# Reordering the last two experts on the tensor and scalar engines, and processing the last expert's hidden activations in two halves

A Trainium2 kernel in raw Bass, reviewed for correctness before it was run.

## The reference

~~~python
import numpy as np
import jax
import jax.numpy as jnp
def _softmax(x, axis=-1):
    return jax.nn.softmax(x, axis=axis)
def _gelu(x):
    return jax.nn.gelu(x, approximate=True)
def _silu(x):
    return jax.nn.silu(x)
def _sigmoid(x):
    return jax.nn.sigmoid(x)
def _layernorm(x, axis=-1, eps=1e-05):
    m = jnp.mean(x, axis=axis, keepdims=True)
    v = jnp.var(x, axis=axis, keepdims=True)
    return (x - m) / jnp.sqrt(v + eps)
def _scatter_add(tgt, idx, src, axis=0):
    return tgt.at[idx].add(src)
def _segment_sum(src, seg, n):
    return jax.ops.segment_sum(src, seg, n)
kernel_name = 'mk_prb_d1_jaxref_r2_dfc1ee'
def setup_inputs(seed: int=0):
    np.random.seed(seed)
    _w = jnp.asarray
    def _L0_attn_setup():
        import jax, jax.numpy as jnp
        import numpy as np
        import math
        NUM_RFS = 512
        DIM = 512
        OUT_DIM = 512
        B, S = (4, 1024)
        def _rfs(xw, ab, AB, gs):
            dot_products = jnp.einsum('...d,rd->...r', xw, ab[:, None] * gs)
            correction = (0.5 * jnp.sum(xw * xw, axis=-1))[..., None] * (ab * ab)
            return 1.0 / math.sqrt(NUM_RFS) * AB * jnp.exp(dot_products - correction)
        key = jax.random.key(seed)
        k1, k2, k3, k4 = jax.random.split(key, 4)
        x = jax.random.normal(k1, (B, S, DIM), dtype=jnp.float32) * 0.03
        input_weights = jax.random.normal(k2, (OUT_DIM, DIM), dtype=jnp.float32) * 0.03
        xis = jax.random.uniform(k3, (NUM_RFS,), dtype=jnp.float32) * 0.5
        proj_matrix = jax.random.normal(k4, (NUM_RFS, DIM), dtype=jnp.float32)
        return {'x': x, 'input_weights': input_weights, 'xis': xis, 'proj_matrix': proj_matrix}
    _L0_attn_in = _L0_attn_setup()
    def _L0_ffn_setup():
        import jax, jax.numpy as jnp
        import numpy as np
        B, S, H = (2, 256, 512)
        E, I = (64, 256)
        K = 8
        G, TG = (8, 4)
        SCALE = 2.5
        T = B * S
        CAP = 256
        def _moe_forward(x, router_w, gate_w, up_w, down_w, shared_gate_w, shared_up_w, shared_down_w):
            b, s, h = x.shape
            tokens = x.reshape(-1, h)
            t = tokens.shape[0]
            logits = tokens @ router_w
            scores = jax.nn.sigmoid(logits)
            eg = E // G
            group_scores = scores.reshape(t, G, eg).max(axis=-1)
            _, sel_groups = jax.lax.top_k(group_scores, TG)
            group_mask = jnp.zeros((t, G), bool).at[jnp.arange(t)[:, None], sel_groups].set(True)
            expert_mask = jnp.repeat(group_mask, eg, axis=1)
            masked_scores = jnp.where(expert_mask, scores, 0.0)
            topk_w, topk_idx = jax.lax.top_k(masked_scores, K)
            topk_w = topk_w / jnp.clip(topk_w.sum(-1, keepdims=True), 1e-09)
            topk_w = topk_w * SCALE
            flat_e = topk_idx.reshape(-1)
            onehot = jax.nn.one_hot(flat_e, E, dtype=jnp.int32)
            prior = jnp.cumsum(onehot, axis=0) - onehot
            pos = jnp.take_along_axis(prior, flat_e[:, None], axis=1)[:, 0]
            valid = (pos < CAP).astype(tokens.dtype)
            pos_c = jnp.minimum(pos, CAP - 1)
            tidx = jnp.repeat(jnp.arange(t), K)
            dispatch = jnp.zeros((E, CAP, h), tokens.dtype)
            dispatch = dispatch.at[flat_e, pos_c].add(tokens[tidx] * valid[:, None])
            g = jnp.einsum('ech,ehi->eci', dispatch, gate_w)
            u = jnp.einsum('ech,ehi->eci', dispatch, up_w)
            expert_out = jnp.einsum('eci,eih->ech', jax.nn.silu(g) * u, down_w)
            gathered = expert_out[flat_e, pos_c]
            contrib = gathered * (topk_w.reshape(-1) * valid)[:, None]
            output = jnp.zeros((t, h), tokens.dtype).at[tidx].add(contrib)
            sg = jax.nn.silu(tokens @ shared_gate_w) * (tokens @ shared_up_w)
            output = output + sg @ shared_down_w
            return output.reshape(b, s, h)
        key = jax.random.key(seed)
        ks = jax.random.split(key, 9)
        s_h = 1.0 / np.sqrt(H)
        s_i = 1.0 / np.sqrt(I)
        return {'x': jax.random.normal(ks[0], (B, S, H), jnp.float32), 'router_w': jax.random.normal(ks[1], (H, E), jnp.float32) * s_h, 'gate_w': jax.random.normal(ks[2], (E, H, I), jnp.float32) * s_h, 'up_w': jax.random.normal(ks[3], (E, H, I), jnp.float32) * s_h, 'down_w': jax.random.normal(ks[4], (E, I, H), jnp.float32) * s_i, 'shared_gate_w': jax.random.normal(ks[5], (H, I), jnp.float32) * s_h, 'shared_up_w': jax.random.normal(ks[6], (H, I), jnp.float32) * s_h, 'shared_down_w': jax.random.normal(ks[7], (I, H), jnp.float32) * s_i}
    _L0_ffn_in = _L0_ffn_setup()
    _d = {'L0_attn_x': _L0_attn_in['x'], 'L0_attn_input_weights': _L0_attn_in['input_weights'], 'L0_attn_xis': _L0_attn_in['xis'], 'L0_attn_proj_matrix': _L0_attn_in['proj_matrix'], 'L0_ffn_router_w': _L0_ffn_in['router_w'], 'L0_ffn_gate_w': _L0_ffn_in['gate_w'], 'L0_ffn_up_w': _L0_ffn_in['up_w'], 'L0_ffn_down_w': _L0_ffn_in['down_w'], 'L0_ffn_shared_gate_w': _L0_ffn_in['shared_gate_w'], 'L0_ffn_shared_up_w': _L0_ffn_in['shared_up_w'], 'L0_ffn_shared_down_w': _L0_ffn_in['shared_down_w']}
    _x0 = _d['L0_attn_x']
    _d['L0_attn_x'] = jax.random.normal(jax.random.fold_in(jax.random.key(seed), 1), (4, 2048, 512), dtype=_x0.dtype)
    del _x0
    return _d
def reference(L0_attn_x, L0_attn_input_weights, L0_attn_xis, L0_attn_proj_matrix, L0_ffn_router_w, L0_ffn_gate_w, L0_ffn_up_w, L0_ffn_down_w, L0_ffn_shared_gate_w, L0_ffn_shared_up_w, L0_ffn_shared_down_w):
    def _L0_attn_ref(x, input_weights, xis, proj_matrix):
        import jax, jax.numpy as jnp
        import numpy as np
        import math
        NUM_RFS = 512
        DIM = 512
        OUT_DIM = 512
        B, S = (4, 1024)
        def _rfs(xw, ab, AB, gs):
            dot_products = jnp.einsum('...d,rd->...r', xw, ab[:, None] * gs)
            correction = (0.5 * jnp.sum(xw * xw, axis=-1))[..., None] * (ab * ab)
            return 1.0 / math.sqrt(NUM_RFS) * AB * jnp.exp(dot_products - correction)
        ab = xis
        AB = jnp.exp(xis)
        weights = _rfs(input_weights, ab, AB, proj_matrix)
        feats = _rfs(x, ab, AB, proj_matrix)
        return jnp.einsum('bsr,or->bso', feats, weights)
    def _L0_ffn_ref(x, router_w, gate_w, up_w, down_w, shared_gate_w, shared_up_w, shared_down_w):
        import jax, jax.numpy as jnp
        import numpy as np
        B, S, H = (2, 256, 512)
        E, I = (64, 256)
        K = 8
        G, TG = (8, 4)
        SCALE = 2.5
        T = B * S
        CAP = 256
        def _moe_forward(x, router_w, gate_w, up_w, down_w, shared_gate_w, shared_up_w, shared_down_w):
            b, s, h = x.shape
            tokens = x.reshape(-1, h)
            t = tokens.shape[0]
            logits = tokens @ router_w
            scores = jax.nn.sigmoid(logits)
            eg = E // G
            group_scores = scores.reshape(t, G, eg).max(axis=-1)
            _, sel_groups = jax.lax.top_k(group_scores, TG)
            group_mask = jnp.zeros((t, G), bool).at[jnp.arange(t)[:, None], sel_groups].set(True)
            expert_mask = jnp.repeat(group_mask, eg, axis=1)
            masked_scores = jnp.where(expert_mask, scores, 0.0)
            topk_w, topk_idx = jax.lax.top_k(masked_scores, K)
            topk_w = topk_w / jnp.clip(topk_w.sum(-1, keepdims=True), 1e-09)
            topk_w = topk_w * SCALE
            flat_e = topk_idx.reshape(-1)
            onehot = jax.nn.one_hot(flat_e, E, dtype=jnp.int32)
            prior = jnp.cumsum(onehot, axis=0) - onehot
            pos = jnp.take_along_axis(prior, flat_e[:, None], axis=1)[:, 0]
            valid = (pos < CAP).astype(tokens.dtype)
            pos_c = jnp.minimum(pos, CAP - 1)
            tidx = jnp.repeat(jnp.arange(t), K)
            dispatch = jnp.zeros((E, CAP, h), tokens.dtype)
            dispatch = dispatch.at[flat_e, pos_c].add(tokens[tidx] * valid[:, None])
            g = jnp.einsum('ech,ehi->eci', dispatch, gate_w)
            u = jnp.einsum('ech,ehi->eci', dispatch, up_w)
            expert_out = jnp.einsum('eci,eih->ech', jax.nn.silu(g) * u, down_w)
            gathered = expert_out[flat_e, pos_c]
            contrib = gathered * (topk_w.reshape(-1) * valid)[:, None]
            output = jnp.zeros((t, h), tokens.dtype).at[tidx].add(contrib)
            sg = jax.nn.silu(tokens @ shared_gate_w) * (tokens @ shared_up_w)
            output = output + sg @ shared_down_w
            return output.reshape(b, s, h)
        return _moe_forward(x, router_w, gate_w, up_w, down_w, shared_gate_w, shared_up_w, shared_down_w)
    x = L0_attn_x
    xn = _layernorm(x, axis=-1)
    x = x + _L0_attn_ref(xn, L0_attn_input_weights, L0_attn_xis, L0_attn_proj_matrix) + _L0_ffn_ref(xn, L0_ffn_router_w, L0_ffn_gate_w, L0_ffn_up_w, L0_ffn_down_w, L0_ffn_shared_gate_w, L0_ffn_shared_up_w, L0_ffn_shared_down_w)
    return x
_drawn_inputs = setup_inputs
def setup_inputs(seed=0):
    import zlib
    import numpy as np
    out = dict(_drawn_inputs(seed))
    spreads = {}
    factors = {'L0_ffn_router_w': 2.97,
     'L0_ffn_gate_w': 2.981,
     'L0_ffn_up_w': 2.79,
     'L0_ffn_down_w': 2.794}
    for name, (base, spread) in spreads.items():
        noise = np.random.default_rng([zlib.crc32(name.encode()), seed]).standard_normal(out[name].shape)
        drawn = base * np.exp(spread * noise) if base else spread * noise
        out[name] = jnp.asarray(drawn.astype(out[name].dtype))
    for name, factor in factors.items():
        out[name] = (out[name] * factor).astype(out[name].dtype)
    return out
~~~

## The kernel before

This version passed the check below.

Parts that the change does not touch are left out, as marked.

~~~python
from contextlib import ExitStack
import concourse.bass as bass
from concourse import mybir
ALU = mybir.AluOpType
ACT = mybir.ActivationFunctionType
F32 = mybir.dt.float32
F32R = mybir.dt.float32r
BF16 = mybir.dt.bfloat16
I32 = mybir.dt.int32
U32 = mybir.dt.uint32
AX_X = mybir.AxisListType.X
P = 128
H = 512
HB = H // P
TOKENS = 8192
GROUP = 512
J = GROUP // P
GROUPS = TOKENS // GROUP
E = 64
EG = 8
RG = E // EG
TOP_GROUPS = 4
K = 8
CAP = 256
CB = CAP // P
I = 256
IB = I // P
SCALE = 2.5
EPS = 1e-5
RSQRT_SEED = 0x5F3759DF
SLOTS = E * CAP
SPARE = CAP
SQ = 32
STD = 3
XN_STD = 32 * STD
XN_QUAD = 16 * (HB + P // SQ)
ROW = H + E
GU = 2 * HB * I
DN = IB * H
BLOCKS = TOKENS // P
CHUNK = 4
CHUNKS = E // CHUNK
E_COLS = slice(48, 48 + CAP)
WARM = 26
# ... lines 45 to 55 left out
def four(i, k):
    return Turn(i + k // 2, k % 2, 1 - k // 2)
def at_least(eng, sem, value):
    if not (isinstance(value, int) and value <= 0):
        eng.wait_ge(sem, value)
def build(nc, x, iw, xis, proj, router_w, gate_w, up_w, down_w, sgate_w, sup_w, sdown_w, out):
    with ExitStack() as ctx:
        def sb(name, shape, dt=F32):
            return ctx.enter_context(nc.sbuf_tensor(name, shape, dt))
        def ps(name, shape):
            return ctx.enter_context(nc.psum_tensor(name, shape, F32))
        def sem(name):
            return ctx.enter_context(nc.semaphore(name))
        rows = nc.dram_tensor("rows", [TOKENS + SPARE, ROW], F32).ap()
        counts_d = nc.dram_tensor("counts_d", [E, 1 + BLOCKS, P], BF16).ap()
# ... lines 71 to 284 left out
        def _(sp):
# ... lines 286 to 441 left out
            def refill(e):
# ... lines 443 to 447 left out
                sp.wait_ge(edn_hi_made, e.n - 1)
                sp.wait_ge(edn_lo_made, e.n - 1)
                load_down(b, down_w[e.n])
            sp.wait_ge(edn_lo_made, 1)
            load_down(0, down_w[2])
            refill(turn(3))
# ... lines 454 to 461 left out
        def _(act):
            copy = ACT.Copy
            def features(s, r, hi, scale=None, psum=pmm):
                act.wait_ge(dot_done, HB * s + r + 1)
                at_least(act, feat_lo_made, HB * s + r - 1)
                act.activation(feat[:, r % 2], psum[r % len(psum)], ACT.Exp, scale=ab[:, r:r + 1]).then_inc(exp_done, 1)
                act.wait_ge(exp_done, HB * s + r + 1)
                if scale is None:
                    act.activation(hi[:, r, :], feat[:, r % 2], copy).then_inc(feat_hi_made, 1)
                else:
                    act.activation(hi[:, r, :], feat[:, r % 2], copy, scale=scale).then_inc(feat_hi_made, 1)
            def hidden(g, i):
                act.wait_ge(gate_done, IB * g.n + i + 1)
                at_least(act, hid_made, IB * g.n + i)
                act.activation(gate_t[:], pmm[0], ACT.Tanh, scale=0.5).then_inc(tanh_done, 1)
            def hidden_hi(g, i):
                act.wait_ge(hid_made, IB * g.n + i + 1)
                act.activation(shid_hi[:, i, :], hid[:], copy).then_inc(hid_hi_made, 1)
            def copy_logits(g):
                act.wait_ge(logits_t_done, g.n + 1)
                at_least(act, chosen_made, g.n)
                act.activation(logits_t, plog, copy).then_inc(logits_t_made, 1)
            def exp_logits(g):
                act.wait_ge(logits_summed, g.n + 1)
                act.activation(expn[:], expn[:], ACT.Exp, scale=-1.0).then_inc(expn_made, 1)
            def hi_half(n, half, dst, psum=ptr):
                act.wait_ge(turned, 2 * n + half + 1)
                act.activation(dst[:, 2 * half:2 * half + 2, :], psum[:], copy).then_inc(xt_hi_made, 1)
            def hi_quad(g, half):
                act.wait_ge(quad_turned, 2 * (g.n - STD) + half + 1)
                act.wait_ge(up_done, IB * (g.n - 1))
                at = slice(2 * half, 2 * half + 2)
                act.activation(xt_hi[g.b][:, at, :], xt_whole[:, at, :], copy).then_inc(xt_hi_made, 1)
            def sum_signs(n):
                for q in range(2):
# ... lines 497 to 503 left out
            def shared_hi(m):
                at = slice(m * GU // 2, (m + 1) * GU // 2)
                act.wait_ge(shared_less_made, m + 1)
                act.activation(sgu_hi[:, at], raw[0][:, at], copy).then_inc(shared_hi_made, 1)
            def first_group(g):
                nxt = g.next()
# ... lines 510 to 513 left out
                act.wait_ge(dn_loaded[0], 16)
                act.activation(sdn_hi[:], raw[0][:, GU:], copy).then_inc(shared_hi_made, 1)
                hidden(g, 0)
                hi_half(nxt.n + 2, 0, xt_hi[nxt.b])
# ... lines 518 to 523 left out
            def second_group(g):
# ... lines 525 to 534 left out
                exp_logits(nxt)
            def gate_up_hi(e, parts=(0, 1)):
                for m in parts:
                    at = slice(m * HB, (m + 1) * HB)
                    act.wait_ge(gu_loaded[e.b][m], 16 * (e.i + 1))
                    act.activation(egu_hi[e.b].rearrange("p (a i q) -> p a i q", i=IB, q=P)[:, at],
                                   egu_raw[e.b][:, at], copy).then_inc(egu_hi_made[m], 1)
            def group(g, last=False):
                nxt = g.next()
                for r in range(HB):
# ... lines 545 to 560 left out
                if last:
                    act.wait_ge(up_done, IB * GROUPS)
                    gate_up_hi(turn(1))
                    sum_signs(1)
# ... lines 565 to 574 left out
            def plain_sum(r):
                act.activation(square[:] if r % 2 == 0 else gate_t[:], iw_raw[:, r, 1:], copy,
                               accum_out=iw_sums[:, 1, r:r + 1]).then_inc(iw_norm_made, 1)
                act.wait_ge(iw_norm_made, HB + r)
# ... lines 579 to 588 left out
            act.wait_ge(less_turned, 1)
            act.activation(less_row[:], ppos[0:6, :], copy).then_inc(less_row_made, 1)
            act.wait_ge(router_less_made, 1)
            act.activation(router[:, :, 0:E], router_raw, copy).then_inc(router_hi_made, 1)
            act.wait_ge(iw_sums_turned, 1)
            act.activation(iw_row[:], ppos[0:6, :], copy).then_inc(iw_row_made, 1)
            for half in range(2):
                hi_half(2, half, xt_hi[0], (ptr, plp)[half])
            shared_hi(0)
            act.wait_ge(ab2_made, 1)
            features(0, 0, wt_hi, scale=ab2[:, 0:1], psum=pdot)
            shared_hi(1)
            features(0, 1, wt_hi, scale=ab2[:, 1:2], psum=pdot)
            copy_logits(turn(0))
            features(0, 2, wt_hi, scale=ab2[:, 2:3], psum=pdot)
            features(0, 3, wt_hi, scale=ab2[:, 3:4], psum=pdot)
            first_group(turn(0))
            second_group(turn(1))
            with act.Fori(1, GROUPS // 2 - 1) as i:
                for b in range(2):
                    group(Turn(i, b))
            group(turn(GROUPS - 2))
            group(turn(GROUPS - 1), last=True)
            def down_hi(e):
                act.wait_ge(dn_loaded[e.b], 16 * (e.i + (2 if e.b == 0 else 1)))
                act.activation(edn_hi[e.b], raw[e.b][:, GU:], copy).then_inc(edn_hi_made, 1)
            def e_turned_hi(e):
                act.wait_ge(e_turned, e.n + 1)
                act.activation(xt_hi[e.b][:, :, E_COLS], ptr_e, copy).then_inc(e_xt_hi_made, 1)
            def e_silu(e):
                act.wait_ge(e_gate_done, e.n + 1)
                at_least(act, e_hid_made, e.n)
                act.activation(gate_t[:], pmm[0], ACT.Silu).then_inc(silu_done, 1)
            def e_hidden_hi(e):
                act.wait_ge(e_hid_made, e.n + 1)
                act.activation(hid_hi[:, e.b].rearrange("p a b -> p (a b)"), hid[:], copy).then_inc(
                    e_hid_hi_made, 1)
            def e_out(e):
                act.wait_ge(slot_w_made, e.n + 1)
                at_least(act, added, 16 * CB * (e.n - 1))
                for c in range(CB):
                    act.wait_ge(down_done, CB * e.n + c + 1)
                    act.activation(outs[e.b][:, c], pout[c], copy, scale=slot_w[e.q][:, c:c + 1]).then_inc(
                        e_out_made, 1)
            def stage(e, next_rows=True, next_weights=True, out_prev=True, look=None):
                if next_rows:
                    e_turned_hi(e.next())
                if next_weights:
                    gate_up_hi(e.next())
                e_silu(e)
                down_hi(e)
                e_hidden_hi(e)
                if out_prev:
                    e_out(e.prev())
                if look is not None:
                    sum_signs(look)
            e_turned_hi(turn(0))
            stage(turn(0), next_weights=False, out_prev=False)
            for b in range(2):
                act.wait_ge(out_stored[b], 16 * GROUPS)
            stage(turn(1))
            with act.Fori(0, CHUNKS - 2) as m:
                for k in range(CHUNK):
                    stage(four(2 * m + 1, k), look=m + 2 if k == 1 else None)
            for n in range(E - 6, E - 1):
                stage(turn(n))
            stage(turn(E - 1), next_rows=False, next_weights=False)
            e_out(turn(E - 1))
        @block.vector
        def _(dve):
            steps = [0]
            def step(ins, base=0, apart=False):
                ins.then_inc(vec_step, 1)
                steps[0] += 1
                dve.wait_ge(vec_step, base + steps[0])
                if apart:
                    dve.memset(wait_carrier[:], 0.0)
            def split(values, rounded, three, lo, made):
                step(dve.tensor_copy(rounded[:], values[:]))
                at = three[:].rearrange("p c t k -> p t c k")
                for k in range(3):
                    if k != lo:
                        dve.tensor_copy(at[:, :, :, k], rounded[:].bitcast(F32))
                dve.tensor_tensor(at[:, :, :, lo], values[:], rounded[:].bitcast(F32), ALU.subtract).then_inc(made, 1)
            def less_first(dst, source, first):
                return dve.tensor_tensor(dst, source, first, ALU.subtract)
            def lo_half(n, half, hi, lo, psum=ptr):
                dve.wait_ge(xt_hi_made, 2 * n + half + 1)
                at = slice(2 * half, 2 * half + 2)
                dve.tensor_tensor(lo[:, at, :], psum[:], hi[:, at, :].bitcast(F32), ALU.subtract).then_inc(
                    xt_lo_made, 1)
            def turn_quad(g, half):
                dve.wait_ge(quad_loaded, 16 * HB * (g.n - STD + 1))
                at_least(dve, xt_hi_made, 2 * (g.n - 1 + 2) + 2)
                at = slice(2 * half, 2 * half + 2)
                dve.transpose(xt_whole[:, at, :].rearrange("p c (k i) -> p c k i", i=SQ),
                              quad_blocks[:, at]).then_inc(quad_turned, 1)
            def lo_quad(g, half):
                dve.wait_ge(xt_hi_made, 2 * (g.n + 2) + half + 1)
                at = slice(2 * half, 2 * half + 2)
                dve.tensor_tensor(xt_lo[g.b][:, at, :], xt_whole[:, at, :], xt_hi[g.b][:, at, :].bitcast(F32),
                                  ALU.subtract).then_inc(xt_lo_made, 1)
            def features_lo(s, r, hi, lo, scale=1.0):
                dve.wait_ge(feat_hi_made, HB * s + r + 1)
                if isinstance(scale, float):
                    ins = dve.tensor_tensor(lo[:, r, :], feat[:, r % 2], hi[:, r, :].bitcast(F32), ALU.subtract)
                else:
                    ins = dve.scalar_tensor_tensor(out=lo[:, r, :], in0=feat[:, r % 2], scalar=scale,
                                                   in1=hi[:, r, :].bitcast(F32), op0=ALU.mult,
                                                   op1=ALU.subtract)
                ins.then_inc(feat_lo_made, 1)
            def moments(g):
                if isinstance(g.n, int) and g.n < STD:
                    dve.wait_ge(x_loaded[g.b], 16 * (g.i + 1))
                else:
                    dve.wait_ge(x_loaded[g.b], (32, 16)[g.b] + 16 * (P // SQ) * (g.i - (1, 0)[g.b]))
                for j in range(J):
# ... lines 706 to 724 left out
            def normalise(g, base):
# ... lines 726 to 742 left out
                dve.wait_ge(xn_made, g.n + 1)
                dve.tensor_copy(xn_first[:], first).then_inc(first_kept, 1)
                dve.wait_ge(first_kept, g.n + 1)
                dve.scalar_tensor_tensor(out=first, in0=mean_var[:, :, 1], scalar=float(H), in1=rstd2[:],
                                         op0=ALU.mult, op1=ALU.mult).then_inc(norm_made, 1)
            def sum_logits(g):
                dve.wait_ge(logits_done, g.n + 1)
# ... lines 750 to 779 left out
            def weigh(g, base):
# ... lines 781 to 786 left out
                dve.scalar_tensor_tensor(out=weight[:], in0=weight[:], scalar=SCALE,
                                         in1=wsum[:].unsqueeze(2).to_broadcast([P, J, E]),
                                         op0=ALU.mult, op1=ALU.mult).then_inc(w_made, 1)
            def count(g):
                at_least(dve, counts_stored[g.b], 32 * g.i)
# ... lines 792 to 802 left out
            def slot_tokens(n):
# ... lines 804 to 810 left out
                dve.scalar_tensor_tensor(out=slot_spare[:], in0=slot_token[:], scalar=float(TOKENS),
                                         in1=slot_id[:], op0=ALU.is_ge, op1=ALU.mult).then_inc(spare_made, 1)
                dve.wait_ge(spare_made, n + 1)
                dve.tensor_tensor(slot_cols[:, bass.ds(CHUNK * CB * n, CHUNK * CB)],
                                  slot_token[:].rearrange("p e c -> p (e c)"),
                                  slot_spare[:].rearrange("p e c -> p (e c)"), ALU.add).then_inc(slot_cols_made, 1)
            def hidden(g, i, base):
                dve.wait_ge(tanh_done, IB * g.n + i + 1)
                step(dve.scalar_tensor_tensor(out=gate_a[:], in0=gate_t[:], scalar=1.0, in1=pmm[0],
                                              op0=ALU.add, op1=ALU.mult), base)
                dve.wait_ge(up_done, IB * g.n + i + 1)
                at_least(dve, hid_hi_made, IB * g.n + i)
                dve.scalar_tensor_tensor(out=hid[:], in0=gate_a[:], scalar=0.5, in1=pmm[1],
                                         op0=ALU.mult, op1=ALU.mult).then_inc(hid_made, 1)
            def hidden_lo(g, i):
                dve.wait_ge(hid_hi_made, IB * g.n + i + 1)
                dve.tensor_tensor(shid_lo[:, i, :], hid[:], shid_hi[:, i, :].bitcast(F32),
                                  ALU.subtract).then_inc(hid_lo_made, 1)
            def output(g, j):
                dve.wait_ge(out_done, J * g.n + j + 1)
                dve.wait_ge(residual_loaded[j // 2], 16 * (g.n + 1))
                tile = outs[j // 2][:, j % 2, :]
                dve.tensor_tensor(tile, pout[j % 2], tile, ALU.add).then_inc(out_free, 1)
            def shared_lo(m):
                at = slice(m * GU // 2, (m + 1) * GU // 2)
                dve.wait_ge(shared_hi_made, m + 1)
                dve.tensor_tensor(sgu_lo[:, at], raw[0][:, at], sgu_hi[:, at].bitcast(F32), ALU.subtract).then_inc(
                    shared_lo_made, 1)
            def shared_down_lo():
                dve.wait_ge(shared_hi_made, 3)
                dve.tensor_tensor(sdn_lo[:], raw[0][:, GU:], sdn_hi[:].bitcast(F32), ALU.subtract).then_inc(
                    shared_lo_made, 1)
            def first_group(g, base):
# ... lines 844 to 877 left out
            def second_group(g, base):
# ... lines 879 to 893 left out
                route(g, base)
            def group(g, base, last=False):
                nxt, later = g.next(), Turn(g.i + 1, g.b)
                features_lo(1 + g.n, 0, feat_hi, feat_lo)
# ... lines 898 to 947 left out
            def gate_up_lo(e, parts=(0, 1)):
                for m in parts:
                    at = slice(m * HB, (m + 1) * HB)
                    dve.wait_ge(egu_hi_made[m], e.n + 1)
                    dve.tensor_tensor(egu_lo[e.b].rearrange("p (a i q) -> p a i q", i=IB, q=P)[:, at],
                                      egu_raw[e.b][:, at],
                                      egu_hi[e.b].bitcast(F32).rearrange("p (a i q) -> p a i q", i=IB, q=P)[:, at],
                                      ALU.subtract).then_inc(egu_lo_made[m], 1)
            dve.memset(wait_carrier[:], 0.0).then_inc(out_free, 2)
            dve.memset(iw_raw[:, :, 0], 0.0).then_inc(pads_made, 1)
# ... lines 958 to 962 left out
            dve.wait_ge(ab2_exp, 1)
            dve.tensor_scalar(ab2[:], ab2[:], 1.0 / H, None, ALU.mult).then_inc(ab2_made, 1)
            dve.wait_ge(proj_loaded[0], 16)
            dve.tensor_copy(less[:, 1], xbuf[1][:, :, 0])
# ... lines 967 to 986 left out
            dve.tensor_tensor(router[:, :, E:], router_raw, router[:, :, 0:E].bitcast(F32),
                              ALU.subtract).then_inc(router_made, 1)
            dve.wait_ge(shared_loaded, 64)
            def less_shared(m):
# ... lines 991 to 1007 left out
            steps[0] = 0
            second_group(turn(1), start)
            start += steps[0] - 2 * per_group
            with dve.Fori(1, GROUPS // 2 - 1) as i:
                for b in range(2):
                    steps[0] = 0
                    group(Turn(i, b), start + per_group * (2 * i + b))
                    assert steps[0] == per_group, steps
            steps[0] = 0
            start += per_group * (GROUPS - 2)
            group(turn(GROUPS - 2), start, last=True)
            start += steps[0]
            steps[0] = 0
            last_group(turn(GROUPS - 1), start)
            def down_lo(e):
                dve.wait_ge(edn_hi_made, e.n + 1)
                dve.tensor_tensor(edn_lo[e.b], raw[e.b][:, GU:], edn_hi[e.b].bitcast(F32),
                                  ALU.subtract).then_inc(edn_lo_made, 1)
            def slot_weights(e):
                at_least(dve, e_out_made, CB * (e.n - 3))
                dve.tensor_copy(slot_w[e.q][:].unsqueeze(2), xe[e.b][:, :, bass.ds(H + e.n, 1)]).then_inc(
                    slot_w_made, 1)
            def e_turned_lo(e):
                dve.wait_ge(e_xt_hi_made, e.n + 1)
                slot_weights(e)
                dve.tensor_tensor(xt_lo[e.b][:, :, E_COLS], ptr_e, xt_hi[e.b][:, :, E_COLS].bitcast(F32),
                                  ALU.subtract).then_inc(e_xt_lo_made, 1)
            def e_hidden(e):
                dve.wait_ge(silu_done, e.n + 1)
                dve.wait_ge(e_up_done, e.n + 1)
                at_least(dve, e_hid_hi_made, e.n)
                at_least(dve, e_hid_lo_made, e.n)
                dve.tensor_tensor(hid[:], gate_t[:], pmm[1], ALU.mult).then_inc(e_hid_made, 1)
            def e_hidden_lo(e):
                dve.wait_ge(e_hid_hi_made, e.n + 1)
                dve.tensor_tensor(hid_lo[:, e.b].rearrange("p a b -> p (a b)"), hid[:],
                                  hid_hi[:, e.b].rearrange("p a b -> p (a b)").bitcast(F32),
                                  ALU.subtract).then_inc(e_hid_lo_made, 1)
            def stage(e, next_rows=True, next_weights=True, look=None):
                if next_rows:
                    e_turned_lo(e.next())
                if next_weights:
                    gate_up_lo(e.next())
                e_hidden(e)
                down_lo(e)
                e_hidden_lo(e)
                if look is not None:
                    look[0](look[1])
            e_turned_lo(turn(0))
            output(turn(GROUPS - 1), 3)
            stage(turn(0), next_weights=False)
            stage(turn(1))
            with dve.Fori(0, CHUNKS - 2) as m:
                for k in range(CHUNK):
                    stage(four(2 * m + 1, k), look=(pass_blocks, None, slot_tokens, None)[k] and (
                        (pass_blocks, None, slot_tokens, None)[k], m + 2))
            for n in range(E - 6, E - 1):
                stage(turn(n))
            stage(turn(E - 1), next_rows=False, next_weights=False)
        @block.tensor
        def _(pe):
            def products(psum, pairs, first=True, final=True):
                for n, (lh, ll, rh, rl) in enumerate(pairs):
                    pe.matmul(psum, lh, rh, start=first and n == 0, stop=False)
                    pe.matmul(psum, lh, rl, start=False, stop=False)
                    ins = pe.matmul(psum, ll, rh, start=False, stop=final and n == len(pairs) - 1)
                return ins
            def turn_half(n, src, half, psum=ptr, free=None):
                at_least(pe, xt_lo_made, 2 * n + half if free is None else free)
                for h in range(2):
                    for j in range(J):
                        block = src[:, j, 2 * half + h:H:HB]
                        ins = pe.transpose(psum[:, h, j * P:(j + 1) * P], block, ident[:])
                ins.then_inc(turned, 1)
            def turn_six(small):
                for c in range(HB):
                    ins = pe.transpose(ppos[0:6, c * P:(c + 1) * P], small[:, c].rearrange("p t k -> p (t k)"),
                                       ident[:])
                return ins
            def projected(r, hi, lo, blocks=range(HB), final=False, psum=pmm):
                at = slice(r * P, (r + 1) * P)
                return products(psum[r % len(psum)], [(proj_hi[:, d, at], proj_lo[:, d, at], hi[:, d, :], lo[:, d, :])
                                             for d in blocks], first=0 in blocks, final=final)
            def iw_correction(r):
                pe.matmul(pdot[r], less_row[:, r * P:(r + 1) * P], iw_row[:], start=False,
                          stop=True).then_inc(dot_done, 1)
            def dense_dots(g, blocks=range(HB)):
                pe.wait_ge(xt_lo_made, 2 * (g.n + 2) + 2)
                for r in blocks:
                    if r < 2:
                        at_least(pe, hid_made, IB * g.n)
                    if isinstance(g.n, int) and g.n == 0 and r < 2:
                        pe.wait_ge(exp_done, r + 1)
                    else:
                        pe.wait_ge(exp_done, HB * (g.n + 1) + r - 1)
                    projected(r, xt_hi[g.b], xt_lo[g.b], final=True).then_inc(dot_done, 1)
            def shared_products(g, i, m, blocks=range(HB)):
                if 0 not in blocks:
                    pass
                elif i == 0:
                    pe.wait_ge(exp_done, HB * (g.n + 2) - 1 + m)
                else:
                    pe.wait_ge(hid_made, IB * g.n + 1)
                final = HB - 1 in blocks
                at = [slice(m * HB * I + h * I + i * P, m * HB * I + h * I + (i + 1) * P) for h in range(HB)]
                ins = products(pmm[m], [(sgu_hi[:, at[h]], sgu_lo[:, at[h]], xt_hi[g.b][:, h, :],
                                         xt_lo[g.b][:, h, :]) for h in blocks],
                               first=0 in blocks, final=final)
                if final:
                    ins.then_inc((gate_done, up_done)[m], 1)
            def logits(g):
                pe.wait_ge(xt_lo_made, 2 * (g.n + 2) + 2)
                at_least(pe, logits_summed, g.n)
                for h in range(HB):
                    for part in (xt_hi, xt_lo):
# ... lines 1123 to 1155 left out
            def shared_down(g, j):
                at = slice(j * P, (j + 1) * P)
                pe.wait_ge(hid_lo_made, IB * (g.n + 1))
                products(pout[j % 2], [(shid_hi[:, i, at], shid_lo[:, i, at], sdn_hi[:, i * H:(i + 1) * H],
                                           sdn_lo[:, i * H:(i + 1) * H]) for i in range(IB)],
                         first=False).then_inc(out_done, 1)
            def output(g, j):
                attention(g, j)
                shared_down(g, j)
            def first_group(g):
# ... lines 1166 to 1185 left out
                output(g, 3)
            def group(g, second=False):
                nxt = g.next()
                dense_dots(g)
# ... lines 1190 to 1227 left out
            for _ in range(WARM):
                pe.transpose(pout[0][:, 0:P], ident[:], ident[:])
            pe.wait_ge(proj_copied, 2)
            turn_half(0, xn, 0, free=0)
# ... lines 1232 to 1246 left out
            pe.wait_ge(less_row_made, 1)
            turn_six(iw_sums3).then_inc(iw_sums_turned, 1)
            projected(3, xt_hi[1], xt_lo[1], (0, 1), psum=pdot)
            pe.wait_ge(xn_made, 1)
            pe.wait_ge(norm_made, 1)
            turn_half(2, xn, 0, free=4)
            pe.wait_ge(iw_row_made, 1)
            turn_half(2, xn, 1, psum=plp, free=4)
            projected(3, xt_hi[1], xt_lo[1], (2, 3), psum=pdot)
            for r in range(HB):
                iw_correction(r)
            pe.wait_ge(router_made, 1)
            logits(turn(0))
            dense_dots(turn(0), (0,))
            pe.wait_ge(consts_made, 1)
            fold_logits(turn(0))
            first_group(turn(0))
            group(turn(1), second=True)
            with pe.Fori(1, GROUPS // 2 - 1) as i:
                for b in range(2):
                    group(Turn(i, b))
            group(turn(GROUPS - 2))
            last_group(turn(GROUPS - 1))
            def e_turn(e):
                pe.wait_ge(gathered[e.b], 16 * CB * (e.i + 1))
                at_least(pe, e_xt_lo_made, e.n)
                for h in range(HB):
                    for c in range(CB):
                        ins = pe.transpose(ptr_e[:, h, c * P:(c + 1) * P], xe[e.b][:, c, h * P:(h + 1) * P],
                                           ident[:])
                ins.then_inc(e_turned, 1)
            def e_gate_up(e, parts=(0, 1)):
                pe.wait_ge(e_xt_lo_made, e.n + 1)
                at_least(pe, e_hid_made, e.n)
                for m in parts:
                    pe.wait_ge(egu_lo_made[m], e.n + 1)
                    for i in range(IB):
                        at = [slice(m * HB * I + h * I + i * P, m * HB * I + h * I + (i + 1) * P)
                              for h in range(HB)]
                        ins = products(pmm[m][:, i * CAP:(i + 1) * CAP], [
                            (egu_hi[e.b][:, at[h]], egu_lo[e.b][:, at[h]], xt_hi[e.b][:, h, E_COLS],
                             xt_lo[e.b][:, h, E_COLS]) for h in range(HB)])
                    ins.then_inc((e_gate_done, e_up_done)[m], 1)
            def e_down(e):
                pe.wait_ge(e_hid_lo_made, e.n + 1)
                pe.wait_ge(edn_lo_made, e.n + 1)
                for c in range(CB):
                    at_least(pe, e_out_made, CB * (e.n - 1) + c + 1)
                    at = slice(c * P, (c + 1) * P)
                    products(pout[c], [
                        (hid_hi[:, e.b, i, at], hid_lo[:, e.b, i, at], edn_hi[e.b][:, i * H:(i + 1) * H],
                         edn_lo[e.b][:, i * H:(i + 1) * H]) for i in range(IB)]).then_inc(down_done, 1)
            e_turn(turn(0))
            output(turn(GROUPS - 1), 3)
            e_gate_up(turn(0), (0,))
            e_turn(turn(1))
            e_gate_up(turn(0), (1,))
            pe.wait_ge(out_free, 2 + J * GROUPS)
            e_turn(turn(2))
            e_gate_up(turn(1))
            e_down(turn(0))
            with pe.Fori(0, CHUNKS - 2) as m:
                for k in range(CHUNK):
                    e = four(2 * m + 1, k)
                    e_turn(e.next())
                    e_gate_up(e)
                    if k == 1:
                        look_up(m + 2)
                    e_down(e.prev())
            for n in range(E - 6, E - 1):
                e_turn(turn(n + 1))
                e_gate_up(turn(n))
                e_down(turn(n - 1))
            e_gate_up(turn(E - 1))
            e_down(turn(E - 2))
            e_down(turn(E - 1))
        @block.gpsimd
        def _(pool):
            steps = [0]
            def step(ins):
                ins.then_inc(pool_step, 1)
                steps[0] += 1
            def wait_apart(sem, value, sink=pool_sink):
                pool.wait_ge(sem, value)
                pool.tensor_tensor(sink[:], pool_carrier[:], pool_carrier[:], ALU.add)
            step(pool.memset(ident[:], 0.0))
            pool.wait_ge(pool_step, steps[0])
            pool.affine_select(out=ident[:], in_=ident[:], compare_op=ALU.not_equal, fill=1.0, base=0,
                               pattern=[[-1, P]], channel_multiplier=1).then_inc(ident_made, 1)
            step(pool.memset(pool_carrier[:], 0.0))
            step(pool.memset(upto[:], 1.0))
            step(pool.memset(ones[:], 1.0))
            step(pool.memset(lower[:], 1.0))
            step(pool.memset(zeros, 0.0))
            step(pool.memset(no_count[:], 0.0))
            step(pool.memset(earlier[0][:, 0, :], 0.0))
            step(pool.memset(jump[:], float(P)))
            step(pool.iota(slot_row_i[:], [[1, CAP]], base=0, channel_multiplier=0))
            step(pool.iota(slot_id_i[:], [[0, CHUNK], [P, CB]], base=0, channel_multiplier=1))
            pool.wait_ge(pool_step, steps[0])
            step(pool.affine_select(out=upto[:], in_=upto[:], compare_op=ALU.is_ge, fill=0.0, base=0,
                                    pattern=[[1, P]], channel_multiplier=-1))
            step(pool.affine_select(out=lower[:], in_=lower[:], compare_op=ALU.is_gt, fill=0.0, base=0,
                                    pattern=[[1, RG], [-1, RG]], channel_multiplier=0))
            step(pool.affine_select(out=jump[:], in_=jump[:], compare_op=ALU.not_equal, fill=(P - 1) / 2, base=0,
                                    pattern=[[0, CHUNK * P]], channel_multiplier=1))
            step(pool.tensor_copy(slot_row[:], slot_row_i[:]))
            step(pool.tensor_copy(slot_id[:], slot_id_i[:]))
            pool.wait_ge(pool_step, steps[0])
# ... lines 1356 to 1363 left out
            with pool.Fori(0, GROUPS // 2) as i:
                for b in range(2):
                    g = Turn(i, b)
                    pool.wait_ge(chosen_made, g.n + 1)
                    for j in range(J):
                        at_least(pool, earlier_made, J * g.n + j)
                        after = earlier[b][:, j + 1, :] if j < J - 1 else earlier[1 - b][:, 0, :]
                        pool.tensor_tensor(after, earlier[b][:, j, :], chosen[:, j, :], ALU.add).then_inc(
                            earlier_made, 1)
            def gather(e):
                for c in range(CB):
                    at = CB * e.n + c
                    pool.indirect_dma_start(
                        out=xe[e.b][:, c, :], out_offset=None, in_=rows,
                        in_offset=bass.IndirectOffsetOnAxis(ap=slot_cols[:, at:at + 1], axis=0),
                        bounds_check=last_row, oob_is_err=True).then_inc(gathered[e.b], 16)
            def add_rows(e):
                at_least(pool, added, 16 * CB * e.n)
                for c in range(CB):
                    at = CB * e.n + c
                    pool.wait_ge(e_out_made, at + 1)
                    pool.indirect_dma_start(
                        out=out, out_offset=bass.IndirectOffsetOnAxis(ap=slot_cols[:, at:at + 1], axis=0),
# ... lines 1387 to 1402 left out
            for n in range(E - 4, E):
                add_rows(turn(n))
            pool.wait_ge(added, 16 * CB * E)
_INS = ['L0_attn_x', 'L0_attn_input_weights', 'L0_attn_xis', 'L0_attn_proj_matrix', 'L0_ffn_router_w',
        'L0_ffn_gate_w', 'L0_ffn_up_w', 'L0_ffn_down_w', 'L0_ffn_shared_gate_w', 'L0_ffn_shared_up_w',
        'L0_ffn_shared_down_w']
def kernel(**inputs):
# ... lines 1410 to 1415 left out
    for name in _INS:
        a = _np.ascontiguousarray(inputs[name])
        arrays[f"in_{name}_dram"] = a
        args.append(nc.dram_tensor(f"in_{name}_dram", a.shape, _mybir.dt.from_np(a.dtype), kind="ExternalInput").ap())
    args.append(nc.dram_tensor("out_0_dram", (TOKENS + SPARE, H), _mybir.dt.from_np(_np.dtype("float32")),
# ... lines 1421 to 1425 left out
~~~

## The change

The change shortens the tail of the expert phase. Gate products may now start once the previous SiLU has read its PSUM tile, and the last two experts interleave gate, down and up products so that the tensor engine has work while the other engines prepare operands. For the last expert the up product signals after each half of I. SiLU times up, the hi/lo split and the down product then run half by half, with the down accumulation spread over the two halves.

~~~diff
--- before.py
+++ after.py
@@ -622,8 +622,11 @@
             def e_hidden_hi(e):
                 act.wait_ge(e_hid_made, e.n + 1)
                 act.activation(hid_hi[:, e.b].rearrange("p a b -> p (a b)"), hid[:], copy).then_inc(
                     e_hid_hi_made, 1)
+            def e_last_hidden_hi(e, i):
+                act.wait_ge(e_hid_made, e.n + i + 1)
+                act.activation(hid_hi[:, e.b, i, :], hid[:, i * CAP:(i + 1) * CAP], copy).then_inc(e_hid_hi_made, 1)
             def e_out(e):
                 act.wait_ge(slot_w_made, e.n + 1)
                 at_least(act, added, 16 * CB * (e.n - 1))
                 for c in range(CB):
@@ -649,11 +652,21 @@
             stage(turn(1))
             with act.Fori(0, CHUNKS - 2) as m:
                 for k in range(CHUNK):
                     stage(four(2 * m + 1, k), look=m + 2 if k == 1 else None)
-            for n in range(E - 6, E - 1):
+            for n in range(E - 6, E - 2):
                 stage(turn(n))
-            stage(turn(E - 1), next_rows=False, next_weights=False)
+            e_turned_hi(turn(E - 1))
+            gate_up_hi(turn(E - 1))
+            e_silu(turn(E - 2))
+            down_hi(turn(E - 2))
+            e_out(turn(E - 3))
+            e_hidden_hi(turn(E - 2))
+            e_silu(turn(E - 1))
+            down_hi(turn(E - 1))
+            e_out(turn(E - 2))
+            for i in range(IB):
+                e_last_hidden_hi(turn(E - 1), i)
             e_out(turn(E - 1))
         @block.vector
         def _(dve):
             steps = [0]
@@ -1037,8 +1050,19 @@
                 dve.wait_ge(e_up_done, e.n + 1)
                 at_least(dve, e_hid_hi_made, e.n)
                 at_least(dve, e_hid_lo_made, e.n)
                 dve.tensor_tensor(hid[:], gate_t[:], pmm[1], ALU.mult).then_inc(e_hid_made, 1)
+            def e_last_hidden(e, i):
+                dve.wait_ge(silu_done, e.n + 1)
+                dve.wait_ge(e_up_done, e.n + i + 1)
+                dve.wait_ge(e_hid_hi_made, e.n)
+                dve.wait_ge(e_hid_lo_made, e.n)
+                at = slice(i * CAP, (i + 1) * CAP)
+                dve.tensor_tensor(hid[:, at], gate_t[:, at], pmm[1][:, at], ALU.mult).then_inc(e_hid_made, 1)
+            def e_last_hidden_lo(e, i):
+                dve.wait_ge(e_hid_hi_made, e.n + i + 1)
+                dve.tensor_tensor(hid_lo[:, e.b, i, :], hid[:, i * CAP:(i + 1) * CAP],
+                                  hid_hi[:, e.b, i, :].bitcast(F32), ALU.subtract).then_inc(e_hid_lo_made, 1)
             def e_hidden_lo(e):
                 dve.wait_ge(e_hid_hi_made, e.n + 1)
                 dve.tensor_tensor(hid_lo[:, e.b].rearrange("p a b -> p (a b)"), hid[:],
                                   hid_hi[:, e.b].rearrange("p a b -> p (a b)").bitcast(F32),
@@ -1062,9 +1086,12 @@
                     stage(four(2 * m + 1, k), look=(pass_blocks, None, slot_tokens, None)[k] and (
                         (pass_blocks, None, slot_tokens, None)[k], m + 2))
             for n in range(E - 6, E - 1):
                 stage(turn(n))
-            stage(turn(E - 1), next_rows=False, next_weights=False)
+            down_lo(turn(E - 1))
+            for i in range(IB):
+                e_last_hidden(turn(E - 1), i)
+                e_last_hidden_lo(turn(E - 1), i)
         @block.tensor
         def _(pe):
             def products(psum, pairs, first=True, final=True):
                 for n, (lh, ll, rh, rl) in enumerate(pairs):
@@ -1276,18 +1303,37 @@
                                            ident[:])
                 ins.then_inc(e_turned, 1)
             def e_gate_up(e, parts=(0, 1)):
                 pe.wait_ge(e_xt_lo_made, e.n + 1)
-                at_least(pe, e_hid_made, e.n)
                 for m in parts:
+                    if m == 0:
+                        at_least(pe, silu_done, e.n)
+                    else:
+                        at_least(pe, e_hid_made, e.n)
                     pe.wait_ge(egu_lo_made[m], e.n + 1)
                     for i in range(IB):
                         at = [slice(m * HB * I + h * I + i * P, m * HB * I + h * I + (i + 1) * P)
                               for h in range(HB)]
                         ins = products(pmm[m][:, i * CAP:(i + 1) * CAP], [
                             (egu_hi[e.b][:, at[h]], egu_lo[e.b][:, at[h]], xt_hi[e.b][:, h, E_COLS],
                              xt_lo[e.b][:, h, E_COLS]) for h in range(HB)])
+                        if m == 1 and i == 0 and isinstance(e.n, int) and e.n == E - 1:
+                            ins.then_inc(e_up_done, 1)
                     ins.then_inc((e_gate_done, e_up_done)[m], 1)
+            def e_last_down(e):
+                pe.wait_ge(edn_lo_made, e.n + 1)
+                for i in range(IB):
+                    pe.wait_ge(e_hid_lo_made, e.n + i + 1)
+                    for c in range(CB):
+                        if i == 0:
+                            pe.wait_ge(e_out_made, CB * (e.n - 1) + c + 1)
+                        at = slice(c * P, (c + 1) * P)
+                        ins = products(pout[c], [(hid_hi[:, e.b, i, at], hid_lo[:, e.b, i, at],
+                                                  edn_hi[e.b][:, i * H:(i + 1) * H],
+                                                  edn_lo[e.b][:, i * H:(i + 1) * H])],
+                                       first=i == 0, final=i == IB - 1)
+                        if i == IB - 1:
+                            ins.then_inc(down_done, 1)
             def e_down(e):
                 pe.wait_ge(e_hid_lo_made, e.n + 1)
                 pe.wait_ge(edn_lo_made, e.n + 1)
                 for c in range(CB):
@@ -1312,15 +1358,20 @@
                     e_gate_up(e)
                     if k == 1:
                         look_up(m + 2)
                     e_down(e.prev())
-            for n in range(E - 6, E - 1):
+            for n in range(E - 6, E - 2):
                 e_turn(turn(n + 1))
                 e_gate_up(turn(n))
                 e_down(turn(n - 1))
-            e_gate_up(turn(E - 1))
+            e_turn(turn(E - 1))
+            e_gate_up(turn(E - 2), (0,))
+            e_down(turn(E - 3))
+            e_gate_up(turn(E - 2), (1,))
+            e_gate_up(turn(E - 1), (0,))
             e_down(turn(E - 2))
-            e_down(turn(E - 1))
+            e_gate_up(turn(E - 1), (1,))
+            e_last_down(turn(E - 1))
         @block.gpsimd
         def _(pool):
             steps = [0]
             def step(ins):
~~~

## The check

The check is the build for the chip, then a run in the instruction-level simulator with its race detector on. The run must end, and the outputs must be finite and agree with the reference within bounds. The ways it can end:

A. it passes
B. a data race: two accesses to the same memory (SBUF, PSUM or DRAM) that nothing orders, a PSUM bank conflict among them
C. a semaphore race: a wait that different increments can meet, or an increment or clear that is not ordered with a wait and can change what the wait sees
D. deadlock or hang: instructions wait on each other for ever, whether the build finds the cycle, the simulator stops, or the run times out
E. NaN or inf turns up in an output or on the way
F. wrong values: finite, but they differ from the reference by more than the check allows
G. a read of memory that was never written or still holds another tile's data, or an access out of bounds
H. the build refuses the kernel: no space, an operand or instruction that the hardware rules do not allow, or a check of the builder such as low-precision accumulation
I. the chip stops the program with an error

## The review, before the run

**Semaphore counts (E = 64, last expert n = 63).** Experts 0..62 leave `e_up_done`, `e_hid_made`, `e_hid_hi_made` and `e_hid_lo_made` at 63. Expert 63 now adds two to each.
- `e_last_hidden` waits for `e_up_done` 64 and 65. These match the extra `ins.then_inc(e_up_done, 1)` at i = 0 and the normal increment at i = 1.
- `e_last_hidden_hi` waits for `e_hid_made` 64/65, `e_last_hidden_lo` for `e_hid_hi_made` 64/65, and `e_last_down` for `e_hid_lo_made` 64/65. All match.
- `down_done` still ends at 128, since only i = 1 increments it.
- Inside the device loop `e.n` is not an int, so the extra increment is not emitted there.

**Deadlock.** The tail's order on the tensor engine is turn 63, gate 62, down 61, up 62, gate 63, down 62, up 63, last down.
- The scalar engine runs silu 62, out 61, hidden_hi 62, silu 63, out 62, the two halves, out 63.
- Down 62 needs `e_hid_lo_made` 63, which needs hidden_hi 62 and so up 62, issued earlier. It also needs out 61, which needs down 61.
- Silu 63 needs gate 63 and hidden 62. The first half's hidden_hi follows out 62, which needs down 62. No cycle was found.

**Gate tile `pmm[0]`.** The new `at_least(pe, silu_done, e.n)` is enough, because in this phase only `e_silu` reads `pmm[0]`. `gate_t` is still protected by `e_silu`'s wait on `e_hid_made`.

**Reused SBUF buffers.**
- `xt_hi[1]` and `egu_hi[1]` for 63 are rewritten after turn 63, which follows gate/up 61.
- `edn_hi[1]` is rewritten by `down_hi(63)` after silu 63, hence after gate 63, which follows down 61. `edn_hi[0]` for 62 follows gate 62, which follows down 60.
- `hid_hi[:, 1]` and `hid_lo[:, 1]` are rewritten only after up 63's first half, which follows down 61.
- `hid` is held by waits for `e_hid_hi_made` and `e_hid_lo_made` at 63. The two halves touch disjoint columns.
- `outs` and `slot_w` keep their waits.

**`pout` in `e_last_down`.** The two open accumulation groups lie in separate banks. `start` is set only at i = 0, and `e_out_made` 125/126 protects the previous contents. The sum is the same products in the same order, so numerics hold.

**Least trusted: `pmm[1]` for expert 63.** `pmm[1]` is 512 fp32 per partition, since `IB * CAP` = 2 × 256. That is 2 KiB, exactly one PSUM bank.
- After i = 0 the tensor engine raises `e_up_done` to 64. It goes straight on to the i = 1 products into `pmm[1][:, 256:512]`, with no wait in between.
- `e_last_hidden(e, 0)` is released by that 64 and reads `pmm[1][:, 0:256]` on the vector engine.
- Its other waits (`silu_done` 64, the two hid counts at 63) and the preceding `down_lo(63)` depend only on work before the up product. Nothing orders the read after i = 1 or holds i = 1 until the read ends.
- The columns are disjoint, but the bank and all four quadrants are shared. The Trainium skill's "PSUM — Partial Sum Buffer" page says any two engines on one bank and quadrant at once collide, disjoint columns included.
- The i = 1 half is 4 × 3 = 12 matmuls of 256 columns. Even at the warm rate of about 107 ns each, that is over 1.2 µs. Down 62 gives silu 63 and `down_lo(63)` time to finish first, so the read very probably starts inside this window.

Before the change, `e_up_done` rose only after both halves, so the vector engine never read this bank under a running matmul. Separate banks for the two halves, or one signal after both, would remove the conflict.

Shapes and dtypes of the new slices are legal, and no new uninitialised read appears.

Chances: A 0.18, B 0.74, C 0.02, D 0.02, E 0.005, F 0.015, G 0.005, H 0.01, I 0.005.

Forecast: B

## The result

The version failed with a data race.

~~~text
PsumBankConflict: PSUM bank conflict (core 0): DVE READ(pmm) and the earlier PE WRITE(pmm) both use PSUM bank 3, partitions 0-31, and nothing orders them: the earlier instruction is PE instruction #7579 and engine DVE is only synchronized with PE instructions through #7567. Two engines may not access one 2048-byte PSUM bank within the same 32-partition quadrant at the same time, reads included and whether or not their bytes overlap (here partitions 0-127 on PE and 0-127 on DVE): the bank is one single-ported RAM per partition and the hardware does not arbitrate. On trn2 the NEFF runs to completion and NRT reports TRAINIUM_NC_ERROR_TYPE_PSUM_COLLISION (NRT_EXEC_COMPLETED_WITH_ERR, code 1004), a colliding read can return corrupted data and a colliding Activation or DVE write is mostly dropped; measured for every pairing of a PE write, an Activation read or write and a DVE read or write in one block, clean across quadrants and across banks. Order the two with a semaphore wait, or put them on different banks. (neuron-cc's scheduler fences such pairs, in a pass concourse does not run; Tile serializes the accesses to each PSUM bank.)
Prior Instruction I-5410 :  PE Matmult out=[dt.float32@pmm_set+768:[[1024, 128], [1, 256]]] in=[dt.float32r@xt_hi1_set+1584:[[2048, 128], [1, 256]], dt.float32r@sgu_lo_set+1920:[[2048, 128], [1, 128]]] start_tensor_calc=False stop_tensor_calc=True tile_size=(128, 128) tile_position=(0, 0)  update:S[e_up_done]++1
Current Instruction I-2821 : DVE TensorTensor wait:S[e_hid_lo_made]>=63 out=[dt.float32@hid_set:[[512, 128], [1, 256]]] in=[dt.float32@gate_t_set:[[512, 128], [1, 256]], dt.float32@pmm_set+512:[[1024, 128], [1, 256]]] op=AluOpType.mult  update:S[e_hid_made]++1
~~~

## The repair

A later version passed the same check. Against the failing version:

~~~diff
--- before.py
+++ after.py
@@ -170,18 +170,19 @@
         pmm2 = ps("pmm", [P, 2, 512])
         pout2 = ps("pout", [P, 2, 512])
         pmm = [pmm2[:, b, :] for b in range(2)]
         pout = [pout2[:, b, :] for b in range(2)]
         plp = ps("plp", [P, 2, 512])
         plog = plp[:, 0, :]
         ppos = plp[:, 1, :]
         plook = [t.rearrange("p (e c t) -> p e c t", e=2, c=CB) for t in (plog, ppos)]
         pdot = [pmm[0], pmm[1], pout[0], pout[1]]
+        last_up = ptr[:, 0, 0:CAP]
         ptr_e = ptr[:].rearrange("p a b -> p (a b)").rearrange("p (h c) -> p h c", h=HB)
         ident_made = sem("ident_made")
         consts_made = sem("consts_made")
         ab_made = sem("ab_made")
         pads_made = sem("pads_made")
         proj_copied = sem("proj_copied")
         iw_norm_made = sem("iw_norm_made")
         iw_sums_made = sem("iw_sums_made")
         iw_sums_turned = sem("iw_sums_turned")
@@ -1051,19 +1052,19 @@
                 at_least(dve, e_hid_hi_made, e.n)
                 at_least(dve, e_hid_lo_made, e.n)
                 dve.tensor_tensor(hid[:], gate_t[:], pmm[1], ALU.mult).then_inc(e_hid_made, 1)
             def e_last_hidden(e, i):
                 dve.wait_ge(silu_done, e.n + 1)
                 dve.wait_ge(e_up_done, e.n + i + 1)
                 dve.wait_ge(e_hid_hi_made, e.n)
                 dve.wait_ge(e_hid_lo_made, e.n)
                 at = slice(i * CAP, (i + 1) * CAP)
-                dve.tensor_tensor(hid[:, at], gate_t[:, at], pmm[1][:, at], ALU.mult).then_inc(e_hid_made, 1)
+                dve.tensor_tensor(hid[:, at], gate_t[:, at], (pmm[1][:, at], last_up)[i], ALU.mult).then_inc(e_hid_made, 1)
             def e_last_hidden_lo(e, i):
                 dve.wait_ge(e_hid_hi_made, e.n + i + 1)
                 dve.tensor_tensor(hid_lo[:, e.b, i, :], hid[:, i * CAP:(i + 1) * CAP],
                                   hid_hi[:, e.b, i, :].bitcast(F32), ALU.subtract).then_inc(e_hid_lo_made, 1)
             def e_hidden_lo(e):
                 dve.wait_ge(e_hid_hi_made, e.n + 1)
                 dve.tensor_tensor(hid_lo[:, e.b].rearrange("p a b -> p (a b)"), hid[:],
                                   hid_hi[:, e.b].rearrange("p a b -> p (a b)").bitcast(F32),
                                   ALU.subtract).then_inc(e_hid_lo_made, 1)
@@ -1307,19 +1308,22 @@
                 for m in parts:
                     if m == 0:
                         at_least(pe, silu_done, e.n)
                     else:
                         at_least(pe, e_hid_made, e.n)
                     pe.wait_ge(egu_lo_made[m], e.n + 1)
                     for i in range(IB):
                         at = [slice(m * HB * I + h * I + i * P, m * HB * I + h * I + (i + 1) * P)
                               for h in range(HB)]
-                        ins = products(pmm[m][:, i * CAP:(i + 1) * CAP], [
+                        place = pmm[m][:, i * CAP:(i + 1) * CAP]
+                        if m == 1 and i == 1 and isinstance(e.n, int) and e.n == E - 1:
+                            place = last_up
+                        ins = products(place, [
                             (egu_hi[e.b][:, at[h]], egu_lo[e.b][:, at[h]], xt_hi[e.b][:, h, E_COLS],
                              xt_lo[e.b][:, h, E_COLS]) for h in range(HB)])
                         if m == 1 and i == 0 and isinstance(e.n, int) and e.n == E - 1:
                             ins.then_inc(e_up_done, 1)
                     ins.then_inc((e_gate_done, e_up_done)[m], 1)
             def e_last_down(e):
                 pe.wait_ge(edn_lo_made, e.n + 1)
                 for i in range(IB):
                     pe.wait_ge(e_hid_lo_made, e.n + i + 1)
~~~

## Which parts matter

Each of these was run through the same check:

- only the part of the repair at lines 179 to 179 (from `ptr_e = ptr[:].rearrange("p a b -> p (a b)").rearrange("p (h c) -> p h`) of the failing version: failed with a data race, as before
- the repair without its part at lines 1060 to 1060 (from `dve.tensor_tensor(hid[:, at], gate_t[:, at], pmm[1][:, at], ALU.mult).`) of the failing version: gave wrong values ("output 0 (4, 2048, 512): relative error 5.931e-02 (under 2e-2 is asked for); farthest at (0, 1718, 313): -4.462878227233887 for -34.9642333984375")
- the repair without its part at lines 1316 to 1316 (from `ins = products(pmm[m][:, i * CAP:(i + 1) * CAP], [`) of the failing version: failed with a data race, as before

## Why

**The fault.** The new tail lets the vector engine read half of a PSUM bank while the tensor engine may still be writing the other half. `pmm[1]` is 512 fp32 per partition, or 2048 bytes, which is one bank. For the last expert (n = 63), `e_gate_up` writes `pmm[m][:, i * CAP:(i + 1) * CAP]`. The half i = 0 fills columns 0–255 and i = 1 fills columns 256–511.

After i = 0 the added line `ins.then_inc(e_up_done, 1)` raises `e_up_done` from 63 to 64. The tensor engine continues into i = 1 with no wait. `e_last_hidden(turn(E - 1), 0)` waits for `e_up_done` at `e.n + i + 1`, which is 64, and then reads `pmm[1][:, at]` with columns 0–255. Its other waits (`silu_done` 64, `e_hid_hi_made` 63, `e_hid_lo_made` 63) do not depend on the i = 1 products.

**The message matches this exactly.**
- The read is `pmm_set+512` with 256 elements, which is the first half of `pmm[1]`. It carries `wait:S[e_hid_lo_made]>=63`, which is `e.n` for the last expert.
- The write is `pmm_set+768` with `update:S[e_up_done]++1`, the last matmul of the second half.
- The tool says the vector engine is synchronized through PE #7567, and the conflict is with #7579. The difference is 12, the 4 × 3 matmuls of one half in `products`. So #7567 is the last matmul of i = 0, and the twelve after it are unordered with the read.

The columns are disjoint, but the bank and the partitions are the same. Before the change, `e_up_done` rose for an expert only after both halves.

**The repair.** It defines `last_up = ptr[:, 0, 0:CAP]`. For the last expert's i = 1 it sets `place = last_up`, and `e_last_hidden` reads `(pmm[1][:, at], last_up)[i]`. After the signal at 64, the tensor engine no longer writes `pmm[1]`, so the early read is alone in its bank. The second read waits for 65, after the `last_up` products.

Reusing `ptr` is safe. Its last contents are expert 63's transposes, and `e_gate_up` waits for `e_xt_lo_made` at 64, which follows both the scalar and the vector reads. No later `e_turn` exists. This cures the fault and does not merely silence the check: the conflicting accesses now go to different banks.

**What the partial runs decide.**
- The `last_up` definition alone changes nothing: the race stays.
- Without the changed destination in `e_gate_up`, the race stays, so that change is what removes it.
- Without the changed operand in `e_last_hidden`, the race is gone but the values are wrong, with relative error 5.931e-02. By the code, the vector engine then multiplies by `pmm[1][:, 256:512]` left from expert 62's up product, because expert 63's second half went elsewhere. That line is needed for the result, not for the ordering.

The rest of the change is untouched by the repair and stands in the passing version. This includes the `silu_done` wait for `pmm[0]`, the interleaved gate, down and up order, the half-by-half hi/lo split and `e_last_down`.

**Not settled.** The report shows missing order. It does not show that the two accesses overlapped in time; it calls the write the earlier one. Raising `e_up_done` once, after both halves, with both `e_last_hidden` calls waiting for 64, should also remove the conflict, at the cost of the early start (not run).

## On a chip

Yes, it can do harm when the read and the i = 1 matmuls overlap in time. The Trainium skill's "PSUM — Partial Sum Buffer" page says that a tensor-engine write and a vector-engine read on one bank and quadrant are not arbitrated even at disjoint columns: the run ends with status 1004 and the read mostly returns wrong data. That they would overlap in this kernel on a chip is not shown.

## The review in hindsight

The review was right, in the letter and in the place. The deciding step was to size `pmm[1]` in bytes (`IB * CAP` fp32 = 2 KiB, one bank). It then asked what the tensor engine does after the new `e_up_done` increment, and found "It goes straight on to the i = 1 products into `pmm[1][:, 256:512]`, with no wait in between." It also checked every other wait of `e_last_hidden` for an indirect ordering before concluding that there was none. Its count of 12 matmuls is the gap between #7567 and #7579, and its suggestion of separate banks is the repair that passed.

One step was weaker than it sounds: "the read very probably starts inside this window". It rests on 107 ns per matmul, a rate not established for these float32r operands, and the report shows no overlap. The missing order alone was enough for the forecast.

## What to carry to other kernels

When a change splits one PSUM result into parts and signals each part as it finishes, check which bank each part lies in, not only which columns. If the producer keeps writing the same bank after the early signal, the consumer's read is unordered with those writes unless some other wait orders them, however disjoint the columns are. Here, putting the later part in another bank removed the conflict, but the producer's destination and the consumer's operand must move together: moving only the destination gave wrong values (by the code, from stale data) with no race reported. Also check that the borrowed bank's last readers are ordered before the new write.
